# Routed-expert input ring: first-tile semaphore split, transpose waits and the order of stores and transposes

A Trainium2 kernel in raw Bass, reviewed for correctness before it was run.

## The reference

~~~python
import numpy as np
import jax
import jax.numpy as jnp
def _softmax(x, axis=-1):
    return jax.nn.softmax(x, axis=axis)
def _gelu(x):
    return jax.nn.gelu(x, approximate=True)
def _silu(x):
    return jax.nn.silu(x)
def _sigmoid(x):
    return jax.nn.sigmoid(x)
def _layernorm(x, axis=-1, eps=1e-05):
    m = jnp.mean(x, axis=axis, keepdims=True)
    v = jnp.var(x, axis=axis, keepdims=True)
    return (x - m) / jnp.sqrt(v + eps)
def _scatter_add(tgt, idx, src, axis=0):
    return tgt.at[idx].add(src)
def _segment_sum(src, seg, n):
    return jax.ops.segment_sum(src, seg, n)
kernel_name = 'mk_adaln_ffn_d1_seqx_r4_a392ab'
def setup_inputs(seed: int=0):
    np.random.seed(seed)
    _w = jnp.asarray
    def _rec_inputs():
        import jax
        import jax.numpy as jnp
        _rk = jax.random.key(seed)
        x = -7.109e-05 + 0.9999 * jax.random.normal(jax.random.fold_in(_rk, 1), (64, 64, 512), jnp.float32)
        _lenS = 64 - jax.random.randint(jax.random.fold_in(_rk, 7), (64,), 0, max(1, 64 // 4) + 1, jnp.int32)
        _lenS2 = 64 - jax.random.randint(jax.random.fold_in(_rk, 8), (64,), 0, max(1, 64 // 4) + 1, jnp.int32)
        itok_B_0_6 = jax.random.randint(jax.random.fold_in(_rk, 11), (64,), 0, 7, jnp.int32)
        return (x, itok_B_0_6)
    x, itok_B_0_6 = _rec_inputs()
    def _L0_cond_setup():
        import jax, jax.numpy as jnp
        import numpy as np
        B, T, D_IN, D_OUT = (16, 512, 512, 512)
        N_ADAPTERS, RANK = (8, 16)
        key = jax.random.key(seed)
        k_x, k_w, k_a, k_b, k_s, k_idx = jax.random.split(key, 6)
        x = jax.random.normal(k_x, (B, T, D_IN), dtype=jnp.float32)
        W = jax.random.normal(k_w, (D_OUT, D_IN), dtype=jnp.float32) * (1.0 / np.sqrt(D_IN))
        A = jax.random.normal(k_a, (N_ADAPTERS, RANK, D_IN), dtype=jnp.float32) * 0.02
        Bm = jax.random.normal(k_b, (N_ADAPTERS, D_OUT, RANK), dtype=jnp.float32) * 0.02
        scalings = jnp.ones((N_ADAPTERS,), dtype=jnp.float32)
        adapter_idx = jax.random.randint(k_idx, (B,), 0, N_ADAPTERS, dtype=jnp.int32)
        return {'x': x, 'W': W, 'A': A, 'Bm': Bm, 'scalings': scalings, 'adapter_idx': adapter_idx}
    _L0_cond_all = _L0_cond_setup()
    _L0_cond_in = {k: v for k, v in _L0_cond_all.items() if k in ('W', 'A', 'Bm', 'scalings')}
    del _L0_cond_all
    def _L0_ffn_setup():
        import jax, jax.numpy as jnp
        import numpy as np
        K_TOP = 2
        key = jax.random.key(seed)
        ks = jax.random.split(key, 6)
        s = 0.02
        B, S, H, D = (4, 256, 512, 256)
        E_SH, E_RT = (2, 16)
        return {'x': jax.random.normal(ks[0], (B, S, H), dtype=jnp.float32), 'Wsh_up': jax.random.normal(ks[1], (E_SH, H, D), dtype=jnp.float32) * s, 'Wsh_down': jax.random.normal(ks[2], (E_SH, D, H), dtype=jnp.float32) * s, 'Wrt_up': jax.random.normal(ks[3], (E_RT, H, D), dtype=jnp.float32) * s, 'Wrt_down': jax.random.normal(ks[4], (E_RT, D, H), dtype=jnp.float32) * s, 'W_router': jax.random.normal(ks[5], (H, E_RT), dtype=jnp.float32) * s}
    _L0_ffn_all = _L0_ffn_setup()
    _L0_ffn_in = {k: v for k, v in _L0_ffn_all.items() if k in ('Wsh_up', 'Wsh_down', 'Wrt_up', 'Wrt_down', 'W_router')}
    del _L0_ffn_all
    return {'x': x, 'itok_B_0_6': itok_B_0_6, 'L0_cond_W': _L0_cond_in['W'], 'L0_cond_A': _L0_cond_in['A'], 'L0_cond_Bm': _L0_cond_in['Bm'], 'L0_cond_scalings': _L0_cond_in['scalings'], 'L0_ffn_Wsh_up': _L0_ffn_in['Wsh_up'], 'L0_ffn_Wsh_down': _L0_ffn_in['Wsh_down'], 'L0_ffn_Wrt_up': _L0_ffn_in['Wrt_up'], 'L0_ffn_Wrt_down': _L0_ffn_in['Wrt_down'], 'L0_ffn_W_router': _L0_ffn_in['W_router']}
def reference(x, itok_B_0_6, L0_cond_W, L0_cond_A, L0_cond_Bm, L0_cond_scalings, L0_ffn_Wsh_up, L0_ffn_Wsh_down, L0_ffn_Wrt_up, L0_ffn_Wrt_down, L0_ffn_W_router):
    import jax
    import jax.numpy as jnp
    def _L0_cond_ref(x, W, A, Bm, scalings, adapter_idx):
        import jax, jax.numpy as jnp
        import numpy as np
        B, T, D_IN, D_OUT = (16, 512, 512, 512)
        N_ADAPTERS, RANK = (8, 16)
        H = jnp.einsum('btd,od->bto', x, W)
        A_b = A[adapter_idx]
        B_b = Bm[adapter_idx]
        s_b = scalings[adapter_idx]
        xa = jnp.einsum('btd,brd->btr', x, A_b)
        delta = jnp.einsum('btr,bor->bto', xa, B_b)
        delta = jax.lax.stop_gradient(delta * s_b[:, None, None])
        return H + delta
    def _L0_ffn_ref(x, Wsh_up, Wsh_down, Wrt_up, Wrt_down, W_router):
        import jax, jax.numpy as jnp
        import numpy as np
        K_TOP = 2
        B, S, H = x.shape
        E_rt = Wrt_up.shape[0]
        xt = x.reshape(B * S, H)
        sh_mid = jax.nn.gelu(jnp.einsum('th,ehd->ted', xt, Wsh_up), approximate=False)
        shared_out = jnp.einsum('ted,edh->th', sh_mid, Wsh_down)
        probs = jax.nn.softmax(xt @ W_router, axis=-1)
        top_v, top_i = jax.lax.top_k(probs, K_TOP)
        gate = jnp.sum(jax.nn.one_hot(top_i, E_rt, dtype=xt.dtype) * top_v[..., None], axis=1)
        rt_mid = jax.nn.gelu(jnp.einsum('th,ehd->ted', xt, Wrt_up), approximate=False)
        routed_out = jnp.einsum('ted,edh->th', rt_mid * gate[:, :, None], Wrt_down)
        return (shared_out + routed_out).reshape(B, S, H)
    x = x + _L0_ffn_ref(_L0_cond_ref(x, L0_cond_W, L0_cond_A, L0_cond_Bm, L0_cond_scalings, itok_B_0_6), L0_ffn_Wsh_up, L0_ffn_Wsh_down, L0_ffn_Wrt_up, L0_ffn_Wrt_down, L0_ffn_W_router)
    return x
_drawn_inputs = setup_inputs
def setup_inputs(seed=0):
    import zlib
    import numpy as np
    out = dict(_drawn_inputs(seed))
    spreads = {'L0_cond_scalings': (1.0, 0.6)}
    factors = {'L0_cond_A': 8.0,
     'L0_cond_Bm': 8.0,
     'L0_ffn_Wrt_up': 3.838,
     'L0_ffn_Wrt_down': 3.641,
     'L0_ffn_W_router': 3.822}
    for name, (base, spread) in spreads.items():
        noise = np.random.default_rng([zlib.crc32(name.encode()), seed]).standard_normal(out[name].shape)
        drawn = base * np.exp(spread * noise) if base else spread * noise
        out[name] = jnp.asarray(drawn.astype(out[name].dtype))
    for name, factor in factors.items():
        out[name] = (out[name] * factor).astype(out[name].dtype)
    return out
~~~

## The kernel before

This version passed the check below.

Parts that the change does not touch are left out, as marked.

~~~python
from contextlib import ExitStack
import concourse.bass as bass
from concourse import mybir
F32 = mybir.dt.float32
BF16 = mybir.dt.bfloat16
F16 = mybir.dt.float16
I32 = mybir.dt.int32
U32 = mybir.dt.uint32
ALU = mybir.AluOpType
ACT = mybir.ActivationFunctionType
AX_X = mybir.AxisListType.X
RMAX = bass.bass_isa.ReduceOp.max
P = 128
B, S, H = 64, 64, 512
TOK = B * S
HK = H // P
D = 256
DM = D // P
E_SH, E_RT = 2, 16
K_TOP = 2
N_AD, RANK = 8, 16
AR = N_AD * RANK
assert AR == P
CHUNK = 256
NT = CHUNK // P
NB = CHUNK // S
NC = TOK // CHUNK
TT = TOK // P
EM = E_SH * DM
EARLY = 6
LATE = NC - EARLY
AHEAD = range(EARLY + 2, EARLY + 6)
NJ = (TOK * K_TOP + E_RT * (P - 1)) // P
NJ_2 = NJ // 2
NJ_ALL = NJ + 1
assert NJ % 2 == 1
assert NJ % 6 == 1
GRP = 8
RING = 3
TURN = 2 * RING
TURNS = NJ // TURN
NG = TT // GRP * K_TOP
WU, WD = HK * D, DM * H
UP_HI, UP_LO, DN_HI, DN_LO = 0, WU, 2 * WU, 2 * WU + WD
WE = 2 * (WU + WD)
SPLITS = 2 * (E_RT + 1)
A_HALF = NC // 2
SCALED = LIN_W, LIN_A, SH_UP, SH_DN, RT_UP, RT_DN, C_EARLY, C_ALL = range(8)
SH_FIRST, SH_REST, ROUTED = range(3)
EXP_ONE = 1 << 23
TOP = 14
BIAS = 127
HEAD = 2 * (TOP + 1) + H.bit_length() - 1 - (TOP + 1)
assert EARLY == NC - EARLY - 4 and EARLY <= A_HALF and NC % 4 == 0 and NC == E_RT and EM == HK and NG == 8
def adaln_moe_kernel(nc, xT, x_rows, idx, WT, AT, BmT, scal, sh_up, sh_dn, rt_w, w_r, out):
    ctx = ExitStack()
    with ctx:
        def sb(name, shape, dt=F32):
            return ctx.enter_context(nc.sbuf_tensor(name, shape, dt))
        def sem(name):
            return ctx.enter_context(nc.semaphore(name))
        def sems(name, n=2):
            return [sem(f"{name}{s}") for s in range(n)]
        xc_dram = nc.dram_tensor("xc_dram", [TOK, H], F32, kind="Internal").ap()
        xcT_dram = nc.dram_tensor("xcT_dram", [NC, P, HK * CHUNK], F32, kind="Internal").ap()
        s_dram = nc.dram_tensor("s_dram", [TOK, H], F32, kind="Internal").ap()
        r_dram = nc.dram_tensor("r_dram", [NJ * P, H], F32, kind="Internal").ap()
        shw = sb("shw", [P, E_SH, WE], F16)
        rtw = sb("rtw", [P, E_RT + 1, WE], F16)
        def arrived(e):
            return rtw[:, bass.ds(e, 1), :].rearrange("p a n -> p (a n)").bitcast(F32)
        w_place, a_place = 13, 14
        w_in = arrived(w_place).rearrange("p (k h) -> p k h", k=HK)
        at_in = arrived(a_place)[:, 0:HK * AR].rearrange("p (k r) -> p k r", k=HK)
        spare = rtw[:, E_RT, :].bitcast(F32)
        condT_in = spare[:, 0:HK * CHUNK]
        xres = spare[:, HK * CHUNK:].rearrange("p (t h) -> p t h", t=NT)
        act_in = [sb(f"act_in{s}", [P, HK, CHUNK]) for s in range(2)]
        rows = [sb(f"rows{s}", [P, NT, H]) for s in range(2)]
        hid = [sb(f"hid{s}", [P, HK, CHUNK]) for s in range(2)]
        xam_both = sb("xam", [P, 2 * CHUNK])
        xam = [xam_both[:, s * CHUNK:(s + 1) * CHUNK] for s in range(2)]
        actT = [v[:].rearrange("p k t -> p (k t)").bitcast(F16).rearrange("p (a k t) -> p a k t", a=2, k=HK) for v in act_in]
        hidT = [v[:].rearrange("p k t -> p (k t)").bitcast(F16).rearrange("p (a k t) -> p a k t", a=2, k=EM) for v in hid]
        arena = sb("arena", [P, HK * CHUNK])
        tmp = sb("tmp", [P, EM * CHUNK])
        mid = [tmp[:, s * D:(s + 1) * D] for s in range(2)]
        xp = [v[:].bitcast(F16).rearrange("p (a k t) -> p a k t", a=2, k=HK) for v in (tmp, arena)]
        midT = [tmp[:, (2 + s) * D:(3 + s) * D].bitcast(F16).rearrange("p (a m t) -> p a m t", a=2, m=DM) for s in range(2)]
        region = sb("region", [P, HK * H + HK * AR + H + HK * E_RT])
        def carve(sizes):
            at, views = 0, []
# ... lines 93 to 187 left out
        bank = [ctx.enter_context(nc.psum_tensor(f"bank{i}", [P, 512], F32)) for i in range(8)]
        XA, COND, XPOSE, LOGIT = bank[0], bank[1:3] + bank[6:8], bank[3:5], bank[5]
        PRE, TOT, INV, TILE_E = bank[6], bank[7], bank[0], bank[5]
        UP, DOWN = bank[1:3], bank[3:5]
        R_UP, R_MT, R_DN = bank[6:8], bank[2:0:-1], bank[3:5]
# ... lines 193 to 217 left out
        tile_col_ready, tile_row_ready = sem("tile_col_ready"), sem("tile_row_ready")
        place_ready, place_used, sorted_ready = sem("place_ready"), sem("place_used"), sem("sorted_ready")
        up_ready, gelu_ready = sem("up_ready"), sem("gelu_ready")
        down_ready, shared_ready = sem("down_ready"), sem("shared_ready")
        x_loaded = sem("x_loaded")
        idx_first, idx_ready = sem("idx_first"), sem("idx_ready")
        xg_loaded = sems("xg_loaded", RING)
        xh_first, xh_ready, xgT_loaded = sem("xh_first"), sem("xh_ready"), sems("xgT_loaded", RING)
        r_up_ready, r_gelu_ready = sem("r_up_ready"), sem("r_gelu_ready")
        midT_psum, midT_ready = sem("midT_psum"), sem("midT_ready")
        r_dn_ready, rrow_ready = sem("r_dn_ready"), sem("rrow_ready")
# ... lines 229 to 242 left out
        def turn(i, m):
            return TURN * i + m, m % RING, 2 * i + m // RING
        def early_condT(c):
            if c == 0:
                return tmp[:]
            return region[:, HK * H:HK * H + HK * CHUNK] if c % 2 == 0 and c < EARLY else condT_in
        def late_condT(s, c=None):
            if c in AHEAD:
# ... lines 251 to 264 left out
        def _(sp):
# ... lines 266 to 293 left out
            def weights_chunk(i, s):
                load_x_ahead(2 * i + s, s, first=(i == 0 and s == 0))
                for r in (2 * s, 2 * s + 1):
                    e = 4 * i + r + 4
                    if e + 1 == w_place:
                        sp.wait_ge(act_used, 2)
                        sp.wait_ge(lin_split, 2)
                    if e + 1 == E_RT:
                        sp.wait_ge(w_split, 2)
                    sp.dma_start(arrived(e + 1), rt_w[:, e, :]).then_inc(w_loaded[e], 16)
                store_cond(2 * i + s, s)
            for i in range(E_RT // 4 - 1):
                for s in range(2):
                    weights_chunk(i, s)
            with sp.Fori(E_RT // 4 - 1, A_HALF - 2) as i:
                for s in range(2):
                    cond_chunk(i, s)
            cond_chunk(A_HALF - 2, 0)
            cond_chunk(A_HALF - 2, 1, more=False)
            def load_condT(c, s, place):
                sp.dma_start(place, chunk_T(xcT_dram, c)).then_inc(condT_loaded[s], 16)
            def load_x(c):
                sp.dma_start(xres, chunk_rows(x_rows, c)).then_inc(x_loaded, 16)
            sp.wait_ge(condT_stored[0], 16)
            sp.wait_ge(act_used, NC - 1)
            load_condT(0, 0, early_condT(0))
            cond_chunk(A_HALF - 1, 0, more=False)
            sp.wait_ge(w_split, SPLITS)
            sp.wait_ge(condT_stored[1], 16)
            load_condT(1, 1, early_condT(1))
            load_x(0)
            cond_chunk(A_HALF - 1, 1, more=False)
            for s in range(2):
                sp.wait_ge(condT_stored[s], 16 * A_HALF)
            def next_condT(c):
                sp.wait_ge(actT_ready, c - 1 if c < EARLY else c)
                load_condT(c, c % 2, early_condT(c))
            def store_early_sums(c):
                sp.wait_ge(shared_ready, NT * c + NT)
                sp.dma_start(chunk_rows(s_dram, c), rows[c % 2][:]).then_inc(rows_stored[c % 2], 16)
                if c + 1 < EARLY:
                    load_x(c + 1)
            sp.wait_ge(cond_ready, TT)
            for c in range(2, 5):
                next_condT(c)
            store_early_sums(0)
            next_condT(5)
            for c in range(1, 3):
                store_early_sums(c)
            next_condT(EARLY)
            def transpose_x(i, m):
                j, r, n = turn(i, m)
                if isinstance(i, int) and j < RING:
                    sp.wait_ge(down_ready, NT * EARLY - NT if m < 2 else NT * EARLY)
                    sp.wait_ge(xh_first, j + 1)
                else:
                    count = j - RING + 1 if isinstance(i, int) else sp.snap(j - RING + 1)
                    sp.wait_ge(sorted_ready, 1)
                    sp.wait_ge(r_up_ready, count)
                    sp.wait_ge(xh_ready, count)
                sp.dma_start_transpose(xgT[r].rearrange("p a k t -> p (a k) t"),
                                       xh[r].rearrange("p a h -> p (a h)")).then_inc(xgT_loaded[r], 16)
            store_early_sums(3)
            transpose_x(0, 0)
            transpose_x(0, 1)
            store_early_sums(4)
            transpose_x(0, 2)
            store_early_sums(5)
            next_condT(EARLY + 1)
            sp.wait_ge(sorted_ready, 1)
            sp.wait_ge(shared_ready, NT * EARLY)
            for c in AHEAD:
                if c >= AHEAD[2]:
                    sp.wait_ge(rows_stored[c % 2], 16 * (A_HALF + EARLY // 2))
                sp.dma_start(late_condT(c % 2, c), chunk_T(xcT_dram, c)).then_inc(ahead_loaded, 16)
            def store_r(j, s):
                sp.wait_ge(rrow_ready, j + 1)
                sp.dma_start(tile_rows(r_dram, j), rrow[s]).then_inc(rrow_stored[s], 16)
            def move_step(i, m):
                j = TURN * i + m
                transpose_x(i + (m + RING) // TURN, (m + RING) % TURN)
                if not (isinstance(i, int) and j == 0):
                    store_r(j - 1, (m - 1) % 2)
            for m in range(TURN):
                move_step(0, m)
            with sp.Fori(1, TURNS - 1) as i:
                for m in range(TURN):
                    move_step(i, m)
            for m in range(NJ - RING - TURN * (TURNS - 1)):
                move_step(TURNS - 1, m)
            for j in range(NJ - RING - 1, NJ):
                store_r(j, j % 2)
            def load_y(c, s):
                sp.dma_start(sum_rows(c), chunk_rows(x_rows, c)).then_inc(y_loaded[s], 16)
            def late_loads(i, s):
                sp.wait_ge(actT_ready, 2 * i + s + 1)
                if 2 * i + s + 2 not in AHEAD:
                    load_condT(2 * i + s + 2, s, late_condT(s))
                sp.wait_ge(y_loaded[s], 16 * (i - EARLY // 2 + 1))
                load_y(2 * i + s + 2, s)
            def store_sums(c):
                sp.wait_ge(weighed, c - EARLY + 1)
                sp.wait_ge(shared_ready, NT * c + NT)
                sp.dma_start(chunk_rows(out, c), sum_rows(c)).then_inc(out_stored, 16)
            def load_early(k, s):
                sp.dma_start(sum_rows(k), chunk_rows(s_dram, k)).then_inc(e_loaded[s], 16)
            sp.wait_ge(r_dn_ready, NJ)
            for s in range(2):
                load_y(EARLY + s, s)
            for s in range(2):
                late_loads(EARLY // 2, s)
            for s in range(2):
                load_early(s, s)
            store_sums(EARLY)
            for i in range(EARLY // 2 + 1, A_HALF - 2):
                for s in range(2):
                    late_loads(i, s)
                    sp.wait_ge(e_loaded[s], 16 * (i - EARLY // 2))
                    load_early(2 * i + s - EARLY, s)
                    store_sums(2 * i + s - 1)
            def store_early(k, n):
                sp.wait_ge(e_weighed, k + n)
                sp.dma_start(out[k * CHUNK:(k + n) * CHUNK, :].rearrange("(t p) h -> p t h", p=P),
                             sum_rows(k, n)).then_inc(e_stored, 16)
            for s in range(2):
                late_loads(A_HALF - 2, s)
            store_early(0, 2)
            for s in range(2):
                store_sums(NC - 5 + s)
            store_sums(NC - 3)
            store_sums(NC - 2)
            for s in range(2):
                sp.wait_ge(c_r_loaded[2 + s], K_TOP * NT * 16 * (EARLY // 2 + 1))
            store_early(2, EARLY - 2)
            sp.wait_ge(weighed, LATE)
            for n in range(TT - NT, TT):
                sp.wait_ge(shared_ready, n + 1)
                sp.dma_start(tile_rows(out, n), sum_rows(NC - 1)[:, n % NT, :]).then_inc(out_stored, 16)
            sp.wait_ge(out_stored, 16 * (LATE + NT - 1))
            sp.wait_ge(e_stored, 2 * 16)
        @block.gpsimd
        def _(pool):
            nc.gpsimd.iota(part_i[:], [[0, 1]], base=0, channel_multiplier=1).then_inc(iotas, 1)
            nc.gpsimd.iota(iota_e[:], [[1, E_RT]], base=0, channel_multiplier=0,
                           allow_small_or_imprecise_dtypes=True).then_inc(iotas, 1)
            nc.gpsimd.iota(tok_no[:], [[P, TT]], base=-TOK // 2, channel_multiplier=1,
                           allow_small_or_imprecise_dtypes=True).then_inc(iotas, 1)
            nc.gpsimd.memset(ident[:], 0.0).then_inc(masks, 1)
            nc.gpsimd.memset(ones[:], 1.0).then_inc(masks, 1)
            nc.gpsimd.memset(lower[:], 1.0).then_inc(masks, 1)
            pool.wait_ge(masks, 3)
            nc.gpsimd.affine_select(out=ident[:], in_=ident[:], compare_op=ALU.not_equal, fill=1.0, base=0,
                                    pattern=[[-1, P]], channel_multiplier=1).then_inc(consts, 1)
            nc.gpsimd.affine_select(out=lower[:], in_=lower[:], compare_op=ALU.is_gt, fill=0.0, base=0,
                                    pattern=[[1, P]], channel_multiplier=-1).then_inc(consts, 1)
            def reduce_max(n, a, b):
                pool.wait_ge(largest_ready, n)
                nc.gpsimd.partition_all_reduce(largest_all[:, a:b], largest[:, a:b], P, RMAX).then_inc(reduced, 1)
            def x_reduce(c, s):
                pool.wait_ge(x_max_ready, c - 1)
                nc.gpsimd.partition_all_reduce(x_max_all[s][:], x_max[s][:], P, RMAX).then_inc(x_reduced, 1)
            reduce_max(1, LIN_W, SH_UP)
            reduce_max(2, SH_UP, RT_UP)
            pool.wait_ge(scale_ready, 1)
            for c in range(2, NC):
                x_reduce(c, c % 2)
                if c == NC // 2 + 1:
                    reduce_max(3, RT_UP, C_ALL)
            reduce_max(4, C_ALL, C_ALL + 1)
            pool.wait_ge(onehot_ready, 1)
            nc.gpsimd.iota(iota_j, [[1, NJ_ALL], [0, GRP]], base=0, channel_multiplier=0,
                           allow_small_or_imprecise_dtypes=True).then_inc(sort_iotas, 1)
            nc.gpsimd.iota(iota_p, [[1, P], [0, GRP // 2]], base=0, channel_multiplier=0,
                           allow_small_or_imprecise_dtypes=True).then_inc(sort_iotas, 1)
            pool.wait_ge(sorted_ready, 1)
            for s in range(2):
                pool.wait_ge(rows_stored[s], 16 * A_HALF)
            def gather(i, m):
                j, r, n = turn(i, m)
                first = isinstance(i, int) and j < 2 * RING
                copied = idx_first if first else idx_ready
                if not first:
                    pool.wait_ge(xh_ready, j - 2 * RING + 1)
                elif j >= RING:
                    pool.wait_ge(xh_first, j - RING + 1)
                nc.gpsimd.tensor_copy(slot_idx[r][:], tok[:, bass.ds(j, 1)]).then_inc(copied, 1)
                pool.wait_ge(sorted_ready, 1)
                pool.wait_ge(copied, j + 1 if first else j - 2 * RING + 1)
                nc.gpsimd.indirect_dma_start(
                    out=xg[r], out_offset=None, in_=xc_dram,
                    in_offset=bass.IndirectOffsetOnAxis(ap=slot_idx[r][:].bitcast(U32), axis=0),
                ).then_inc(xg_loaded[r], 16)
            for m in range(TURN):
                gather(0, m)
            with pool.Fori(1, TURNS) as i:
                for m in range(TURN):
                    gather(i, m)
            gather(TURNS, 0)
            def gather_back(c, slot, used=None, before=0):
                if used is not None:
                    pool.wait_ge(used, before)
                for r in range(K_TOP):
                    for t in range(NT):
                        n = c * NT + t
                        nc.gpsimd.indirect_dma_start(
                            out=routed_row(slot, r, t), out_offset=None, in_=r_dram,
                            in_offset=bass.IndirectOffsetOnAxis(ap=pos[:, r, n:n + 1].bitcast(U32), axis=0),
                        ).then_inc(c_r_loaded[slot], 16)
            pool.wait_ge(r_dn_ready, NJ)
            for s in range(2):
                pool.wait_ge(rrow_stored[s], 16 * (NJ_2 + 1 - s))
            for s in range(2):
                gather_back(EARLY + s, s)
            for k in range(2):
                gather_back(k, 2 + k)
            gather_back(EARLY + 2, 0, weighed, 1)
            for k in range(2, EARLY):
                gather_back(EARLY + k + 1, 1 - k % 2, weighed, k)
                gather_back(k, 2 + k % 2, e_weighed, k - 1)
            gather_back(NC - 3, 1, weighed, LATE - 4)
            for s in range(2):
                gather_back(NC - 2 + s, 2 + s, e_weighed, EARLY + s - 1)
        @block.scalar
        def _(act):
            def high(dst, src, n):
                nc.scalar.activation(dst, src, ACT.Copy, scale=col(scale, n).bitcast(F32)).then_inc(w_half, 1)
            def high_shared(u):
                part, place, n = shared_w(u)
                nc.scalar.activation(part(0), place, ACT.Copy, scale=col(scale, n).bitcast(F32)).then_inc(w_half, 1)
            def high_routed(e):
                act.wait_ge(w_split, 2 * e + 1)
                high(rtw[:, bass.ds(e, 1), UP_HI:UP_HI + WU].rearrange("p a n -> p (a n)"), arrived(e + 1)[:, 0:WU], RT_UP)
                act.wait_ge(w_split, 2 * e + 2)
                high(rtw[:, bass.ds(e, 1), DN_HI:DN_HI + WD].rearrange("p a n -> p (a n)"), arrived(e + 1)[:, WU:], RT_DN)
            def high_condT(c, s, n=C_ALL, early=False, place=None):
                if c in AHEAD:
                    act.wait_ge(ahead_loaded, 16 * len(AHEAD))
                else:
                    act.wait_ge(condT_loaded[s], 8 * (c - s) + 16 - (8 * len(AHEAD) if c > AHEAD[0] else 0))
                if early and c < 2:
                    act.wait_ge(act_used, NC - 1 + c)
                else:
# ... lines 536 to 574 left out
            def cond_step(i, s, first=False):
                c = 2 * i + s
                cond_T(c - 1, i - 1 + s, 1 - s, first)
                cond_rows(i, s, first and s)
            act.wait_ge(scale_ready, 1)
            high_linear(wt[:, 0], w_in, LIN_W)
# ... lines 581 to 628 left out
            def gelus(c, s, n=SH_REST, early=False, blocks=range(EM)):
                if early and c == 0:
                    act.wait_ge(actT_ready, 1)
                else:
# ... lines 633 to 638 left out
            def high_hid(c, s, n=SH_REST, early=False):
                place = tmp[:] if early else late_tmp(s)
                if early and c < 2:
                    act.wait_ge(condT_stored[s], 16 * A_HALF)
                else:
# ... lines 644 to 667 left out
            def r_gelu(j, s):
                act.wait_ge(r_up_ready, j + 1)
                nc.scalar.activation(mid[s], R_UP[s][:, 0:D], ACT.Gelu, scale=col(un_up, ROUTED)).then_inc(r_gelu_ready, 1)
            def r_high(i, m):
                j, r, n = turn(i, m)
                act.wait_ge(xg_loaded[r], 16 * (n + 1))
                if not (isinstance(i, int) and j < RING):
                    act.wait_ge(xgT_loaded[r], 16 * n)
                nc.scalar.activation(xh[r][:, 0], xg[r], ACT.Copy, scale=col(scale, C_ALL).bitcast(F32)).then_inc(xh_half, 1)
# ... lines 677 to 681 left out
            def r_step(i, m):
                j = TURN * i + m
                r_gelu(j, m % 2)
                r_high(i + (m + RING) // TURN, (m + RING) % TURN)
                if not (isinstance(i, int) and j == 0):
                    r_rows(j - 1, RING * i + (m - 1) // 2, (m - 1) % 2, isinstance(i, int) and j < 3)
            r_high(0, 0)
            high_condT(EARLY, 0, early=True)
            r_high(0, 1)
            r_high(0, 2)
            for m in range(TURN):
                r_step(0, m)
            with act.Fori(1, TURNS - 1) as i:
                for m in range(TURN):
                    r_step(i, m)
            for m in range(NJ - RING - TURN * (TURNS - 1)):
                r_step(TURNS - 1, m)
            high_condT(EARLY + 1, 1, place=early_condT(EARLY + 1))
# ... lines 700 to 719 left out
        def _(dve):
# ... lines 721 to 941 left out
            link(nc.vector.tensor_copy(hi_f[:], hi_i[:]))
            link(nc.vector.tensor_copy(lo_f[:], lo_i[:]))
            low_early(3)
            link(nc.vector.tensor_scalar(past[:], a[:], part_f[:], None, ALU.is_le))
            link(nc.vector.tensor_reduce(tile_col[:], past[:], AX_X, ALU.add))
            nc.vector.tensor_scalar(tile_col[:], tile_col[:], float(E_RT - 1), None, ALU.min).then_inc(tile_col_ready, 1)
            dve.wait_ge(sort_iotas, 2)
            def places(g):
                i, s = g // 2, g % 2
                at = slice(i * GRP, (i + 1) * GRP)
                half = GRP // 2
                if g >= 2:
                    dve.wait_ge(place_used, g - 1)
                nc.vector.tensor_tensor(in_val[s], iota_j, hi_f[:, s, at].unsqueeze(1).to_broadcast([P, NJ_ALL, GRP]),
                                        ALU.is_equal).then_inc(val_found, 1)
                for h in range(2):
                    lo = lo_f[:, s, i * GRP + h * half:i * GRP + (h + 1) * half]
                    nc.vector.tensor_tensor(in_part[s][:, :, h * half:(h + 1) * half], iota_p,
                                            lo.unsqueeze(1).to_broadcast([P, P, half]), ALU.is_equal)
                dve.wait_ge(val_found, g + 1)
                nc.vector.tensor_tensor(in_val[s], in_val[s], tok_no[:, at].unsqueeze(1).to_broadcast([P, NJ_ALL, GRP]),
                                        ALU.mult).then_inc(place_ready, 1)
            for g in range(2):
                places(g)
            low_early_hid(2)
            add_x(1)
            low_early(4)
            for g in range(2, 5):
                places(g)
            dve.wait_ge(tile_row_ready, 1)
            for n in (0, 2):
                nc.vector.tensor_copy(tile_e[:, :, n:n + 2], TILE_E[0:1, n:n + NJ_ALL].rearrange("p (i m) -> p i m", m=2))
            add_x(2, range(1))
            low_early_hid(3)
            add_x(2, range(1, NT))
            places(5)
            scales(4, C_ALL, C_ALL + 1)
            result_scales(SH_REST, C_ALL, SH_UP, SH_DN)
            result_scales(ROUTED, C_ALL, RT_UP, RT_DN)
            for g in range(6, NG):
                places(g)
            dve.wait_ge(place_used, NG)
            nc.vector.tensor_scalar(tok[:], INV[:, 0:NJ_ALL], float(TOK // 2), None, ALU.add).then_inc(sorted_ready, 1)
            add_x(3, range(1))
            low_early(5)
            low_early_hid(4)
            add_x(3, range(1, NT))
            low_early_hid(5)
            add_x(4, range(1))
            def low_x(i, m):
                j, r, n = turn(i, m)
                first = isinstance(i, int) and j < RING
                dve.wait_ge(xh_half, j + 1)
                nc.vector.scalar_tensor_tensor(xh[r][:, 1], xg[r], col(scale, C_ALL).bitcast(F32), xh[r][:, 0],
                                               ALU.mult, ALU.subtract).then_inc(xh_first if first else xh_ready, 1)
            def split_midT(j, s):
                dve.wait_ge(midT_psum, j + 1)
                src = R_MT[s][:, 0:D].rearrange("p (m t) -> p m t", m=DM)
                nc.vector.tensor_scalar(midT[s][:, 0], src, col(to_mid, ROUTED), None, ALU.mult).then_inc(midT_half, 1)
                dve.wait_ge(midT_half, j + 1)
                nc.vector.scalar_tensor_tensor(midT[s][:, 1], src, col(to_mid, ROUTED), midT[s][:, 0],
                                               ALU.mult, ALU.subtract).then_inc(midT_ready, 1)
            low_x(0, 0)
            add_x(4, range(1, NT))
            low_x(0, 1)
            low_x(0, 2)
            add_x(5)
            low_early(EARLY)
            def split_step(i, m):
                low_x(i + (m + RING) // TURN, (m + RING) % TURN)
                split_midT(TURN * i + m, m % 2)
            with dve.Fori(0, TURNS - 1) as i:
                for m in range(TURN):
                    split_step(i, m)
            for m in range(NJ - RING - TURN * (TURNS - 1)):
                split_step(TURNS - 1, m)
            low_condT(EARLY + 1, 1, early_condT(EARLY + 1))
            for j in range(NJ - RING, NJ):
                split_midT(j, j % 2)
            dve.wait_ge(exp_ready, 1)
            link(nc.vector.tensor_reduce(zsum[:], lg[:], AX_X, ALU.add))
            link(nc.vector.reciprocal(gate[:, 0, :], zsum[:]))
            link(nc.vector.tensor_tensor(gate[:, 1, :], gate[:, 0, :], best[:, :, 1], ALU.mult))
            def low_hid(c, s):
                dve.wait_ge(hid_half, c + 1)
                nc.vector.scalar_tensor_tensor(hidT[s][:, 1], by_block(late_tmp(s)), col(to_mid, SH_REST),
                                               hidT[s][:, 0], ALU.mult, ALU.subtract).then_inc(hid_ready, 1)
            def add_routed(c, r, slot, signal):
                for t in range(NT):
                    y = sum_rows(c)[:, t, :]
                    last = nc.vector.scalar_tensor_tensor(y, routed_row(slot, r, t), gate[:, r, bass.ds(c * NT + t, 1)], y,
                                                          ALU.mult, ALU.add)
                last.then_inc(signal, 1)
            def weigh(c, slot, m, n, half, done):
                dve.wait_ge(c_r_loaded[slot], K_TOP * NT * 16 * m)
                add_routed(c, 0, slot, half)
                dve.wait_ge(half, n)
                add_routed(c, 1, slot, done)
            def weigh_late(i, s, last=False):
                m = i - EARLY // 2 + 1
                dve.wait_ge(y_loaded[s], 16 * m)
                slot, nth = (2 + s, EARLY // 2 + 1) if last else (s, m)
                weigh(2 * i + s, slot, nth, 2 * i + s - EARLY + 1, half_weighed, weighed)
# ... lines 1045 to 1078 left out
        def _(pe):
            mm = nc.tensor.matmul
            PASSES = ((0, 0), (0, 1), (1, 0))
            def adapter_inputs(c, i, s, first=False, whole=False):
# ... lines 1083 to 1088 left out
                for k in range(HK):
                    for n, (ap, bp) in enumerate(PASSES[0:1] if whole else PASSES):
                        last = mm(XA[:, 0:CHUNK], at_in[:, k, :] if whole else at_[:, ap, k, :],
                                  act_in[s][:, k, :] if whole else xp[s][:, bp, k, :],
                                  start=(k == 0 and n == 0), stop=(k == HK - 1 and (whole or n == 2)))
                last.then_inc(xa_ready, 1)
            def cond_products(c, s, t, whole=False):
# ... lines 1096 to 1098 left out
                for k in range(HK):
                    for n, (ap, bp) in enumerate(PASSES[0:1] if whole else PASSES):
                        last = mm(COND[NT * s + t][:], act_in[s][:, k, at] if whole else xp[s][:, ap, k, at],
                                  w_in[:, k, :] if whole else wt[:, bp, k, :], start=(k == 0 and n == 0), stop=False)
                if t == NT - 1:
                    last.then_inc(act_used, 1)
# ... lines 1105 to 1151 left out
            def inversion_products(g):
                pe.wait_ge(place_ready, g + 1)
                for n in range(GRP):
                    last = mm(INV[:, 0:NJ_ALL], in_part[g % 2][:, :, n], in_val[g % 2][:, :, n],
                              start=(g == 0 and n == 0), stop=(g == NG - 1 and n == GRP - 1))
                last.then_inc(place_used, 1)
            def shared_up(i, s, first=False, blocks=range(EM)):
                c = 2 * i + s
                pe.wait_ge(actT_ready, c + 1)
                for em in blocks:
                    e, m = em // DM, em % DM
                    if not (first and em < 2):
                        pe.wait_ge(gelu_ready, EM * c + em - 1)
                    for k in range(HK):
                        for n, (wp, xp) in enumerate(PASSES):
                            w0 = (UP_HI, UP_LO)[wp] + k * D + m * P
                            last = mm(UP[em % 2][:, 0:CHUNK], shw[:, e, w0:w0 + P], actT[s][:, xp, k, :],
                                      start=(k == 0 and n == 0), stop=(k == HK - 1 and n == 2))
                    last.then_inc(up_ready, 1)
            def shared_down(i, s, first=False, tiles=range(NT)):
                c = 2 * i + s
                pe.wait_ge(hid_ready, c + 1)
                for t in tiles:
                    if not first:
                        pe.wait_ge(shared_ready, NT * c - NT + t + 1)
                    for em in range(EM):
                        for n, (xp, wp) in enumerate(PASSES):
                            w0 = (DN_HI, DN_LO)[wp] + em % DM * H
                            last = mm(DOWN[t][:], hidT[s][:, xp, em, t * P:(t + 1) * P], shw[:, em // DM, w0:w0 + H],
                                      start=(em == 0 and n == 0), stop=(em == EM - 1 and n == 2))
                    last.then_inc(down_ready, 1)
            pe.wait_ge(w_split, 2)
# ... lines 1184 to 1213 left out
            def r_experts(i):
                return nc.values_load_multi_w_load_instructions(
                    tile_e[0:1, bass.ds(i, 1), 0:4].rearrange("p a m -> p (a m)"), engines=(mybir.EngineType.PE,), min_val=0, max_val=E_RT - 1,
                    skip_runtime_bounds_check_because="a count of experts, cut off at the last one by the vector engine")[1]
            def r_up(i, m, e, first=False):
                j, r, n = turn(i, m)
# ... lines 1220 to 1223 left out
                for k in range(HK):
                    for n, (xp, wp) in enumerate(PASSES):
                        w0 = (UP_HI, UP_LO)[wp] + k * D
                        last = mm(R_UP[s][:, 0:D], xgT[r][:, xp, k, :], rtw[:, bass.ds(e, 1), w0:w0 + D].rearrange("p a d -> p (a d)"),
                                  start=(k == 0 and n == 0), stop=(k == HK - 1 and n == 2))
                last.then_inc(r_up_ready, 1)
            def r_transpose_mid(j, s, first=False):
                pe.wait_ge(r_gelu_ready, j + 1)
# ... lines 1232 to 1236 left out
            def r_down(j, s, e, first=False):
# ... lines 1238 to 1240 left out
                for m in range(DM):
                    for n, (xp, wp) in enumerate(PASSES):
                        w0 = (DN_HI, DN_LO)[wp] + m * H
                        last = mm(R_DN[s][:], midT[s][:, xp, m, :], rtw[:, bass.ds(e, 1), w0:w0 + H].rearrange("p a h -> p (a h)"),
                                  start=(m == 0 and n == 0), stop=(m == DM - 1 and n == 2))
                last.then_inc(r_dn_ready, 1)
            pe.wait_ge(w_split, SPLITS)
            pe.wait_ge(sorted_ready, 1)
            pe.wait_ge(gelu_ready, EM * EARLY)
            def r_round(i, m, e, first=False):
                j, s = TURN * i + m, m % 2
                r_down(j, s, e[s], first)
                r_transpose_mid(j + 1, 1 - s, first and m == 0)
                r_up(i + (m + 2) // TURN, (m + 2) % TURN, e[2 + s])
            def r_turn(i, first=False):
                for m in range(0, TURN, 2):
                    e = r_experts(RING * i + m // 2)
                    r_round(i, m, e, first and m == 0)
                    r_round(i, m + 1, e, first and m == 0)
            shared_down(2, 1)
            e = r_experts(0)
# ... lines 1262 to 1266 left out
            with pe.Fori(1, TURNS - 1) as i:
                r_turn(i)
            for m in range(0, TURN - 2, 2):
                e = r_experts(RING * (TURNS - 1) + m // 2)
                r_round(TURNS - 1, m, e)
                r_round(TURNS - 1, m + 1, e)
            e = r_experts(NJ_2 - 1)
            r_round(TURNS - 1, TURN - 2, e)
            r_down(NJ - 2, 1, e[1])
            r_transpose_mid(NJ - 1, 0)
# ... lines 1277 to 1288 left out
def kernel(x, itok_B_0_6, L0_cond_W, L0_cond_A, L0_cond_Bm, L0_cond_scalings, L0_ffn_Wsh_up, L0_ffn_Wsh_down,
# ... lines 1290 to 1313 left out
    args = [nc.dram_tensor(name, v.shape, mybir.dt.from_np(v.dtype), kind="ExternalInput").ap()
            for name, v in arrays.items()]
    out = nc.dram_tensor("out", [TOK, H], F32, kind="ExternalOutput").ap()
# ... lines 1317 to 1320 left out
~~~

## The change

The change lightens the sync queue's work in the routed-expert pipeline. The transpose of a tile no longer waits on `r_up_ready` or takes a snapshot of the count, because the scalar engine's `r_gelu` already orders the earlier reader before the split halves are made. Each finished row tile is stored before the next transpose is issued. The limit for the tiles counted by `xh_first` grows from `RING` to `FIRST = RING + 1`, the one for `idx_first` from `2 * RING` to `2 * RING + 1`, and the transpose and gather counts are shifted to match.

~~~diff
--- before.py
+++ after.py
@@ -37,8 +37,9 @@
 assert NJ % 6 == 1
 GRP = 8
 RING = 3
 TURN = 2 * RING
+FIRST = RING + 1
 TURNS = NJ // TURN
 NG = TT // GRP * K_TOP
 WU, WD = HK * D, DM * H
 UP_HI, UP_LO, DN_HI, DN_LO = 0, WU, 2 * WU, 2 * WU + WD
@@ -344,14 +345,13 @@
             def transpose_x(i, m):
                 j, r, n = turn(i, m)
                 if isinstance(i, int) and j < RING:
                     sp.wait_ge(down_ready, NT * EARLY - NT if m < 2 else NT * EARLY)
+                sp.wait_ge(sorted_ready, 1)
+                if isinstance(i, int) and j < FIRST:
                     sp.wait_ge(xh_first, j + 1)
                 else:
-                    count = j - RING + 1 if isinstance(i, int) else sp.snap(j - RING + 1)
-                    sp.wait_ge(sorted_ready, 1)
-                    sp.wait_ge(r_up_ready, count)
-                    sp.wait_ge(xh_ready, count)
+                    sp.wait_ge(xh_ready, j - FIRST + 1)
                 sp.dma_start_transpose(xgT[r].rearrange("p a k t -> p (a k) t"),
                                        xh[r].rearrange("p a h -> p (a h)")).then_inc(xgT_loaded[r], 16)
             store_early_sums(3)
             transpose_x(0, 0)
@@ -370,11 +370,11 @@
                 sp.wait_ge(rrow_ready, j + 1)
                 sp.dma_start(tile_rows(r_dram, j), rrow[s]).then_inc(rrow_stored[s], 16)
             def move_step(i, m):
                 j = TURN * i + m
-                transpose_x(i + (m + RING) // TURN, (m + RING) % TURN)
                 if not (isinstance(i, int) and j == 0):
                     store_r(j - 1, (m - 1) % 2)
+                transpose_x(i + (m + RING) // TURN, (m + RING) % TURN)
             for m in range(TURN):
                 move_step(0, m)
             with sp.Fori(1, TURNS - 1) as i:
                 for m in range(TURN):
@@ -469,17 +469,17 @@
             for s in range(2):
                 pool.wait_ge(rows_stored[s], 16 * A_HALF)
             def gather(i, m):
                 j, r, n = turn(i, m)
-                first = isinstance(i, int) and j < 2 * RING
+                first = isinstance(i, int) and j < 2 * RING + 1
                 copied = idx_first if first else idx_ready
                 if not first:
-                    pool.wait_ge(xh_ready, j - 2 * RING + 1)
+                    pool.wait_ge(xh_ready, j - RING - FIRST + 1)
                 elif j >= RING:
                     pool.wait_ge(xh_first, j - RING + 1)
                 nc.gpsimd.tensor_copy(slot_idx[r][:], tok[:, bass.ds(j, 1)]).then_inc(copied, 1)
                 pool.wait_ge(sorted_ready, 1)
-                pool.wait_ge(copied, j + 1 if first else j - 2 * RING + 1)
+                pool.wait_ge(copied, j + 1 if first else j - 2 * RING)
                 nc.gpsimd.indirect_dma_start(
                     out=xg[r], out_offset=None, in_=xc_dram,
                     in_offset=bass.IndirectOffsetOnAxis(ap=slot_idx[r][:].bitcast(U32), axis=0),
                 ).then_inc(xg_loaded[r], 16)
@@ -989,9 +989,9 @@
             low_early_hid(5)
             add_x(4, range(1))
             def low_x(i, m):
                 j, r, n = turn(i, m)
-                first = isinstance(i, int) and j < RING
+                first = isinstance(i, int) and j < FIRST
                 dve.wait_ge(xh_half, j + 1)
                 nc.vector.scalar_tensor_tensor(xh[r][:, 1], xg[r], col(scale, C_ALL).bitcast(F32), xh[r][:, 0],
                                                ALU.mult, ALU.subtract).then_inc(xh_first if first else xh_ready, 1)
             def split_midT(j, s):
~~~

## The check

The check is the build for the chip, then a run in the instruction-level simulator with its race detector on. The run must end, and the outputs must be finite and agree with the reference within bounds. The ways it can end:

A. it passes
B. a data race: two accesses to the same memory (SBUF, PSUM or DRAM) that nothing orders, a PSUM bank conflict among them
C. a semaphore race: a wait that different increments can meet, or an increment or clear that is not ordered with a wait and can change what the wait sees
D. deadlock or hang: instructions wait on each other for ever, whether the build finds the cycle, the simulator stops, or the run times out
E. NaN or inf turns up in an output or on the way
F. wrong values: finite, but they differ from the reference by more than the check allows
G. a read of memory that was never written or still holds another tile's data, or an access out of bounds
H. the build refuses the kernel: no space, an operand or instruction that the hardware rules do not allow, or a check of the builder such as low-precision accumulation
I. the chip stops the program with an error

## The review, before the run

Constants: NJ = 79, TURN = 6, TURNS = 13, RING = 3, FIRST = 4.

**Dropped `r_up_ready` wait: safe.** Transpose j overwrites `xgT[r]`, which `r_up(j-3)` reads. `r_step` runs `r_gelu(j-3)` before `r_high(j)`, and that gelu waits for `r_up_ready >= j-2`, the old count. `xh_half`, `low_x(j)` and the transpose's xh wait carry the order on.

**Earlier `sorted_ready` wait: safe.** The first gathers already wait for it, so xh data cannot exist sooner.

**Store before transpose: no cycle.** `store_r(j-1)` needs `r_rows(j-1)`. That needs `r_up(j)`, `r_down(j-1)` and the gather of tile j+3. All of these rest on transposes up to j, issued by `move_step(j-3)` or earlier.

**Where `first` is true.** Every test is `isinstance(i, int) and j < ...`, so a tile inside a `Fori` is never first.
- Before its loop, DVE unrolls only `low_x(0, 0..2)`. Tile 3 runs in `dve.Fori(0, TURNS - 1)`, where i is a loop value. It therefore raises `xh_ready`, and `xh_first` ends at 3.
- Pool unrolls `gather(0, 0..5)`. Tile 6 runs in `pool.Fori(1, TURNS)`, so `j < 2 * RING + 1` adds nothing. Its copy raises `idx_ready`.

**Pool, tile 6.** These are the lines that deserve the least trust.
- `pool.wait_ge(xh_ready, j - RING - FIRST + 1)` is 6-3-4+1 = 0, so it holds back nothing. The old count was 1, meaning `low_x(3)` was done.
- The last real gate was gather 5's `xh_first >= 3`, which means `low_x(2)`. Nothing tells Pool that gather 3 has landed or that tile 3 has been read.
- `tensor_copy(slot_idx[0], ...)` then overwrites gather 3's indices.
- `pool.wait_ge(copied, ... j - 2 * RING)` is `idx_ready >= 0`, while this copy makes the count 1. The indirect DMA reads `slot_idx[0]` without waiting for the copy that fills it. For every later j the copy makes the count j-5 and the wait asks for j-6, so each gather waits only for the previous copy.
- The DMA writes `xg[0]`, which gather 3 also writes and which `r_high(3)` and `low_x(3)` have yet to read.

Program order on Pool does not cover the copy. The Trainium skill's GPSIMD Engine Reference says consecutive Pool instructions are no barrier between the Q7 cores. The skill's page on DMA says that two DMAs on one queue do not order their writes, and that two in flight on one semaphore can meet a wait early. Here `xg_loaded[0] >= 32` can be met by a mix of gathers 3 and 6.

For j >= 7 the `xh_ready` count would be off as well. Tile 3 raises `xh_ready`, so `low_x(j-3)` makes it j-5, but the wait asks for j-6. Each gather is released one tile too early.

**SP, tile 3.** `move_step(0, 0)` calls `transpose_x(0, 3)` with integers, so it waits for `xh_first >= 4`. Only 3 increments exist, so SP stops for ever. Transposes 4 to 8 would also wait for one `xh_ready` too few, but they are never reached.

**Which comes first.** Gather 6 needs only `xh_first >= 3`, so Pool issues it straight after gather 5. The simulator can declare a hang only once nothing else can run, and by then the unordered accesses to `slot_idx[0]` and `xg[0]` have happened. A detector that stops at the access reports the data race. One that reports only at the end would let the hang show first.

Shapes, dtypes, tile aliasing and numerics are unchanged. SBUF and PSUM use do not grow.

Chances: A 1%, B 55%, C 8%, D 33%, E 0%, F 1%, G 1%, H 1%, I 0%.

Forecast: B.

## The result

The version failed with a data race.

~~~text
RaceCondition: Single-core race (core 0)
WRITE(slot_idx0) without proper synchronization with prior op READ(slot_idx0) that updates xg_loaded0 to 32, but this WRITE only waited on xg_loaded0 >= 16.
Prior Instruction I-573 :  PL DMACopy out=[dt.float32@region_set:[[3136, 128], [1, 512]]] in=[dt.float32@xc_dram_set:[[512, 4096], [1, 512]], dt.uint32@slot_idx0_set:[[1, 128], [1, 1]], R[Pool_last_index_571]] queue=qPoolDynamic mode=Copy oob_is_err=True cce_op=AluOpType.bypass single_packet=False ant_dge_precooked=False  update:S[xg_loaded0]+=16
Current Instruction I-598 :  PL TensorCopy out=[dt.int32@slot_idx0_set:[[1, 128], [1, 1]]] in=[dt.int32@tok_set:R[Pool_tmp_601][[80, 128], [1, 1]]]  update:S[idx_ready]++1
~~~

## The repair

A later version passed the same check. Against the failing version:

~~~diff
--- before.py
+++ after.py
@@ -336,27 +336,27 @@
                     load_x(c + 1)
             sp.wait_ge(cond_ready, TT)
             for c in range(2, 5):
                 next_condT(c)
             store_early_sums(0)
             next_condT(5)
             for c in range(1, 3):
                 store_early_sums(c)
             next_condT(EARLY)
-            def transpose_x(i, m):
+            def transpose_x(i, m, done=None):
                 j, r, n = turn(i, m)
                 if isinstance(i, int) and j < RING:
                     sp.wait_ge(down_ready, NT * EARLY - NT if m < 2 else NT * EARLY)
                 sp.wait_ge(sorted_ready, 1)
                 if isinstance(i, int) and j < FIRST:
                     sp.wait_ge(xh_first, j + 1)
                 else:
-                    sp.wait_ge(xh_ready, j - FIRST + 1)
+                    sp.wait_ge(xh_ready, done)
                 sp.dma_start_transpose(xgT[r].rearrange("p a k t -> p (a k) t"),
                                        xh[r].rearrange("p a h -> p (a h)")).then_inc(xgT_loaded[r], 16)
             store_early_sums(3)
             transpose_x(0, 0)
             transpose_x(0, 1)
             store_early_sums(4)
             transpose_x(0, 2)
             store_early_sums(5)
             next_condT(EARLY + 1)
@@ -367,19 +367,19 @@
                     sp.wait_ge(rows_stored[c % 2], 16 * (A_HALF + EARLY // 2))
                 sp.dma_start(late_condT(c % 2, c), chunk_T(xcT_dram, c)).then_inc(ahead_loaded, 16)
             def store_r(j, s):
                 sp.wait_ge(rrow_ready, j + 1)
                 sp.dma_start(tile_rows(r_dram, j), rrow[s]).then_inc(rrow_stored[s], 16)
             def move_step(i, m):
                 j = TURN * i + m
                 if not (isinstance(i, int) and j == 0):
                     store_r(j - 1, (m - 1) % 2)
-                transpose_x(i + (m + RING) // TURN, (m + RING) % TURN)
+                transpose_x(i + (m + RING) // TURN, (m + RING) % TURN, j)
             for m in range(TURN):
                 move_step(0, m)
             with sp.Fori(1, TURNS - 1) as i:
                 for m in range(TURN):
                     move_step(i, m)
             for m in range(NJ - RING - TURN * (TURNS - 1)):
                 move_step(TURNS - 1, m)
             for j in range(NJ - RING - 1, NJ):
                 store_r(j, j % 2)
@@ -477,24 +477,23 @@
                 elif j >= RING:
                     pool.wait_ge(xh_first, j - RING + 1)
                 nc.gpsimd.tensor_copy(slot_idx[r][:], tok[:, bass.ds(j, 1)]).then_inc(copied, 1)
                 pool.wait_ge(sorted_ready, 1)
                 pool.wait_ge(copied, j + 1 if first else j - 2 * RING)
                 nc.gpsimd.indirect_dma_start(
                     out=xg[r], out_offset=None, in_=xc_dram,
                     in_offset=bass.IndirectOffsetOnAxis(ap=slot_idx[r][:].bitcast(U32), axis=0),
                 ).then_inc(xg_loaded[r], 16)
-            for m in range(TURN):
+            for m in range(TURN + 1):
                 gather(0, m)
             with pool.Fori(1, TURNS) as i:
                 for m in range(TURN):
-                    gather(i, m)
-            gather(TURNS, 0)
+                    gather(i, m + 1)
             def gather_back(c, slot, used=None, before=0):
                 if used is not None:
                     pool.wait_ge(used, before)
                 for r in range(K_TOP):
                     for t in range(NT):
                         n = c * NT + t
                         nc.gpsimd.indirect_dma_start(
                             out=routed_row(slot, r, t), out_offset=None, in_=r_dram,
                             in_offset=bass.IndirectOffsetOnAxis(ap=pos[:, r, n:n + 1].bitcast(U32), axis=0),
@@ -1004,19 +1003,21 @@
             low_x(0, 0)
             add_x(4, range(1, NT))
             low_x(0, 1)
             low_x(0, 2)
             add_x(5)
             low_early(EARLY)
             def split_step(i, m):
                 low_x(i + (m + RING) // TURN, (m + RING) % TURN)
                 split_midT(TURN * i + m, m % 2)
-            with dve.Fori(0, TURNS - 1) as i:
+            for m in range(TURN):
+                split_step(0, m)
+            with dve.Fori(1, TURNS - 1) as i:
                 for m in range(TURN):
                     split_step(i, m)
             for m in range(NJ - RING - TURN * (TURNS - 1)):
                 split_step(TURNS - 1, m)
             low_condT(EARLY + 1, 1, early_condT(EARLY + 1))
             for j in range(NJ - RING, NJ):
                 split_midT(j, j % 2)
             dve.wait_ge(exp_ready, 1)
             link(nc.vector.tensor_reduce(zsum[:], lg[:], AX_X, ALU.add))
~~~

## Which parts matter

Each of these was run through the same check:

- the repair without its part at lines 353 to 353 (from `sp.wait_ge(xh_ready, j - FIRST + 1)`) of the failing version: passed the check
- only the part of the repair at lines 486 to 486 (from `for m in range(TURN):`) of the failing version: deadlocked ("DeadlockException: Deadlock detected! / simulate(): machine quiescent with 10 timeline(s) still parked — deadlock: /   core 0 I-1484: parked on SemWait { wait: SyncWait { sync_type: semaphore, id: 195, ant_name: Some("r_up_ready"), wait_mode: sem_ge_imm, wait_value: Some(4), wait_reg: None }, receive_overhead_ns: 8 }")
- the repair without its part at lines 486 to 486 (from `for m in range(TURN):`) of the failing version: deadlocked ("DeadlockException: Deadlock detected! / simulate(): machine quiescent with 14 timeline(s) still parked — deadlock: /   core 0 I-1462: parked on SemWait { wait: SyncWait { sync_type: semaphore, id: 187, ant_name: Some("xg_loaded0"), wait_mode: sem_ge_imm, wait_value: Some(48), wait_reg: None }, receive_overhead_ns: 4 }")
- the repair without its part at lines 1013 to 1013 (from `with dve.Fori(0, TURNS - 1) as i:`) of the failing version: deadlocked ("DeadlockException: Deadlock detected! / simulate(): machine quiescent with 10 timeline(s) still parked — deadlock: /   core 0 I-1467: parked on SemWait { wait: SyncWait { sync_type: semaphore, id: 195, ant_name: Some("r_up_ready"), wait_mode: sem_ge_imm, wait_value: Some(4), wait_reg: None }, receive_overhead_ns: 8 }")
- only the part of the repair at lines 345 to 345 (from `def transpose_x(i, m):`) of the failing version: failed with a data race, as before
- only the part of the repair at lines 490 to 491 (from `gather(i, m)`) of the failing version: failed with a data race, as before

## Why

**The fault.** Increments move from `xh_ready` to `xh_first` (and from `idx_ready` to `idx_first`) only where `isinstance(i, int) and j < ...` holds. The change raised these limits to tile 3 on the vector engine (`j < FIRST`) and tile 6 on Pool (`j < 2 * RING + 1`). Both tiles still ran inside a `Fori`, where `i` is not an integer. The waits were renumbered, but the increments did not move.

**The message, counted.**
- Gathers 0 and 3 both use slot 0, and raise `xg_loaded[0]` to 16 and 32.
- Gather 6 is the next user of `slot_idx[0]`. It is the first trip of `pool.Fori(1, TURNS)` with m = 0, so it is not first.
- Its wait is `xh_ready >= 6-3-4+1 = 0`, which holds back nothing. Before the change the count was 1, raised by `low_x(3)`.
- Pool's last effective gate on another engine is gather 5's `xh_first >= 3`, raised by `low_x(2)`. Through `r_high` this reaches back only to `xg_loaded[0] >= 16`.
- The `tensor_copy` into `slot_idx[0]` is therefore not ordered after gather 3's read of the same bytes. The message says this: the read takes `xg_loaded0` to 32, the write waited for 16, and the write updates `idx_ready`.

By the same counts, gather 6 also waits for `idx_ready >= 0`, so not for its own index copy. It may also write `xg[0]` too early. The message reports neither.

**A hang stands behind the race.** SP comes to `transpose_x(0, 3)` in `move_step(0, 0)` and waits for `xh_first >= 4`. On the vector engine `low_x(0, 0..2)` stand before `dve.Fori(0, TURNS - 1)` and raise it to 3. `low_x(3)`, in the loop's first trip, raises `xh_ready` instead. This is not a cycle: no line gives the fourth increment.

Two runs agree. With only line 486, and with everything except line 1013, the kernel deadlocks with an instruction parked on `r_up_ready` 4. The printed wait with that count is `r_gelu(3)`. `r_up(3)` reads the `xgT[0]` that transpose 3 fills. The message names no engine.

**What removes it.** Three parts belong together.
- Line 486, `range(TURN + 1)`, unrolls gather 6. It then waits for `xh_first >= 4` and counts on `idx_first`.
- Lines 490–491 shift the loop to tiles 7 to 78 and drop `gather(TURNS, 0)`.
- Line 1013 unrolls the vector engine's first turn, so `low_x(3)` raises `xh_first` to 4. `low_x(k)` for k ≥ 4 then makes `xh_ready` k-3, as the waits expect.

This is a cure. `low_x(3)` follows `r_high(3)`, which waits for `xg_loaded[0] >= 32`, so gather 3 has landed and its tile has been read.

Without line 486, tile 6 is never gathered, and the run parks on `xg_loaded0` 48, which is the count `r_high(6)` asks for. With only lines 490–491 the race remains. There the first loop tile is 7, and its `xh_ready >= 1` is met by `low_x(3)` instead of `low_x(4)`, but which buffer that run reported is not printed. Leaving out only lines 490–491 was not run; by the code, tile 6 would be gathered twice.

**What is not involved.** Line 353 (`done`) gives the same number, (j+3)-4+1 = j, and the repair passed without it. Lines 345 and 376 only carry that argument. The dropped `r_up_ready` wait and the store placed before the transpose remain in the passing version.

## On a chip

Yes: SP's wait for `xh_first >= 4` can never be met on a chip either, which rests on the code and on the simulated deadlocks of the partial repairs. Gather 6, which does not wait for tile 3 to be read, could also overwrite unread rows before that. Nothing was run on a chip.

## The review in hindsight

The review was right in both letter and cause. The deciding step was "Every test is `isinstance(i, int) and j < ...`, so a tile inside a `Fori` is never first", followed by asking where tiles 3 and 6 are issued. From there the zero count at gather 6 and the copy that "overwrites gather 3's indices" are the very access the tool reported.

It also found the hang at `transpose_x(0, 3)` and weighed the two by when each can show: Pool needs only `xh_first >= 3` to reach the racing copy, while a hang is declared once nothing else can run. The result bears this out, and the two partial repairs parked on `r_up_ready` 4 agree with the hang.

One true remark is incomplete: "Transposes 4 to 8 would also wait for one `xh_ready` too few" stops short. With `low_x(3)` on `xh_ready`, tile k makes the count k-2, while the wait asks for k-3 for every k from 4 on, in the loop as well.

## What to carry to other kernels

When start-up tiles and loop tiles count on different semaphores, moving the border means checking three things together: the test, the wait counts, and whether the unrolled part on every engine that raises or awaits the semaphore reaches the new border. Write out the first tile on each side of the border and check that its producer really raises the semaphore its consumer awaits. A wait that comes out at zero orders nothing, and one above the last increment never ends. Here, unrolling Pool alone, or leaving either engine's unrolling out of the repair, ended in a deadlock instead of the race.
